# A change to a kernel

A Trainium2 kernel in Tile. Each change is traced through the code before it is run; then its result is given, and at the end why.

## The inputs

From the reference program:

~~~python
kernel_name = 'mk_gnn_resnorm_d2_gnn_r32_04fd47'
~~~

The reference program's inputs, by name, type and shape:

~~~text
x: float32 [3125, 128]
src: int32 [100000]
dst: int32 [100000]
edge_attr_16: float32 [100000, 16]
edge_type_4: int32 [100000]
L0_gnn_W: float32 [128, 128]
L0_gnn_b: float32 [128]
L1_gnn_rel_emb: float32 [4, 8]
L1_gnn_W_l: float32 [4, 128, 512]
L1_gnn_b_l: float32 [4, 512]
L1_gnn_W_r: float32 [4, 128, 512]
L1_gnn_b_r: float32 [4, 512]
L1_gnn_W_e: float32 [4, 24, 512]
L1_gnn_att: float32 [4, 4, 128]
L1_gnn_bias: float32 [4, 128]
L1_gnn_gate: float32 [4]
L1_gnn_g1: float32 [128]
L1_gnn_bt1: float32 [128]
L1_gnn_g2: float32 [128]
L1_gnn_bt2: float32 [128]
L1_gnn_Wf1: float32 [128, 256]
L1_gnn_bf1: float32 [256]
L1_gnn_Wf2: float32 [256, 128]
L1_gnn_bf2: float32 [128]
~~~

## The kernel

This version passes the check below. Parts that the changes do not touch are left out, as marked.

~~~python
from contextlib import ExitStack
import concourse.bass as bass
import concourse.tile as tile
from concourse import mybir
from concourse.bass import ds
from concourse.masks import make_identity
from concourse._compat import with_exitstack
F32 = mybir.dt.float32
I32 = mybir.dt.int32
U16 = mybir.dt.uint16
BF16 = mybir.dt.bfloat16
AF = mybir.ActivationFunctionType
OP = mybir.AluOpType
AX = mybir.AxisListType
ENG = mybir.EngineType
PSUM = bass.MemoryType.PSUM
DRAM = bass.MemoryType.DRAM
P = 128
N = 3125
E = 100000
F = 128
# ... lines 22 to 43 left out
def general(ctx: ExitStack, tc: tile.TileContext, a, out):
# ... lines 45 to 62 left out
    key_i = consts.tile([P, NTC * P], I32, name="key_i")
    rel_i = consts.tile([P, NTC * P], I32, name="rel_i")
# ... lines 65 to 67 left out
    last1_i = consts.tile([P, NK], I32, name="last1_i")
    last0_i = consts.tile([P, NBLK], I32, name="last0_i")
    with tc.tile_pool(name="srt", bufs=1) as srt, tc.tile_pool(name="srt2", bufs=3) as srt2, \
            tc.tile_pool(name="srtp", bufs=1, space=PSUM) as srtp:
        dst_i = srt.tile([EP, EJ], I32, name="dst_i")
        typ_i = srt.tile([EP, EJ], I32, name="typ_i")
        src_i = srt.tile([EP, EJ], I32, name="src_i")
# ... lines 75 to 85 left out
        lt_i = srt.tile([EP, EP], I32, name="lt_i")
# ... lines 87 to 103 left out
        for c in range(NCH):
# ... lines 105 to 109 left out
            nc.gpsimd.tensor_copy(pay[:, :, 0:1].bitcast(I32), src_i[:, cols].unsqueeze(2))
# ... lines 111 to 113 left out
        for c in range(NCH):
            for k in range(NK):
                junk = srt2.tile([EP, CJ], BF16, name="junk")
                nc.vector.tensor_scalar(junk, key_b[:, c * CJ:(c + 1) * CJ], float(k), 0.0,
                                        op0=OP.is_equal, op1=OP.add, accum_out=cnt[:, c, k:k + 1])
# ... lines 119 to 127 left out
        til_i = srt.tile([P, NK], I32, name="til_i")
# ... lines 129 to 151 left out
        nc.vector.tensor_reduce(til_b, til.rearrange("p (b r) -> p b r", r=R), AX.X, OP.add)
# ... lines 153 to 165 left out
        blk_i = srt.tile([P, NTC * P], I32, name="blk_i")
        nc.vector.tensor_scalar(blk_i, key_i, 2, None, op0=OP.logical_shift_right)
        nc.vector.tensor_scalar(rel_i, key_i, 3, None, op0=OP.bitwise_and)
        for keep, of in ((keep0, blk_i), (keep1, key_f)):
            nc.vector.memset(keep[:, 0:1], 0.0)
            nc.vector.tensor_tensor(keep[:, 1:], of[:, 1:], of[:, :NTC * P - 1], op=OP.is_equal)
        nc.vector.tensor_scalar(drop1, keep1, 1.0, 2.0 * BIG, op0=OP.subtract, op1=OP.mult)
        for c in range(NCH):
# ... lines 174 to 176 left out
            for k in range(NK):
                mask = srt2.tile([EP, CJ], U16, name="mask")
                nc.vector.tensor_scalar(mask, key_b[:, cols], float(k), None, op0=OP.is_equal)
# ... lines 180 to 183 left out
            pos_i = srt2.tile([EP, CJ], I32, name="pos_i", bufs=2)
            nc.vector.tensor_scalar(pos_i, pos, -1.0, None, op0=OP.add)
            tl_i = srt2.tile([EP, CJ], I32, name="tl_i", bufs=2)
            nc.vector.tensor_scalar(tl_i, pos_i, 7, None, op0=OP.logical_shift_right)
            nc.vector.tensor_scalar(pos_i, pos_i, P - 1, None, op0=OP.bitwise_and)
            idx = srt.tile([EP, CJ], I32, name=f"idx{c}")
# ... lines 190 to 199 left out
    def src_of(t):
        return bass.IndirectOffsetOnAxis(ap=sp[:, t, 0:1].bitcast(I32), axis=0)
    h_all = edges.tile([NB, NBLK, F], F32, name="h_all")
    with tc.tile_pool(name="l0c", bufs=1) as l0c, tc.tile_pool(name="l0", bufs=4) as l0, \
            tc.tile_pool(name="l0p", bufs=4, space=PSUM) as l0p:
# ... lines 205 to 214 left out
        accp = l0.tile([NB, F + 1], F32, name="acc0")
        nc.vector.memset(accp, 0.0)
        for t in range(NT):
# ... lines 218 to 221 left out
            s = l0.tile([P, NB], F32, name="s0")
            nc.vector.tensor_scalar(s, iota_nb, sp[:, t, 1:2], None, op0=OP.is_equal)
            ps = l0p.tile([NB, F + 1], F32, name="ps0")
            nc.tensor.matmul(ps, s, g, start=True, stop=True)
            acc = l0.tile([NB, F + 1], F32, name="acc0")
# ... lines 227 to 240 left out
    with tc.tile_pool(name="m0c", bufs=1) as m0c, tc.tile_pool(name="m0", bufs=3) as m0, \
            tc.tile_pool(name="m0p", bufs=2, space=PSUM) as m0p:
# ... lines 243 to 248 left out
        for b in range(NBLK):
            n = NB if b < NBLK - 1 else NLAST
            xb = m0.tile([NB, F], F32, name="xb")
            if n < NB:
                nc.vector.memset(xb, 0.0)
            nc.scalar.dma_start(xb[:n], a["x"][b * NB:b * NB + n, :])
            sb = m0.tile([NB, F + 1], F32, name="sb")
# ... lines 256 to 258 left out
            deg = m0.tile([NB, 1], F32, name="deg")
            nc.vector.tensor_scalar_max(deg, sb[:, F:F + 1], 1.0)
            nc.vector.reciprocal(deg, deg)
            mean = m0.tile([NB, F], F32, name="mean")
# ... lines 263 to 265 left out
            mt = m0.tile([F, NB], F32, name="mt")
# ... lines 267 to 269 left out
            y = m0.tile([NB, F], F32, name="y")
            nc.vector.tensor_add(y, yp, b0)
            e = m0.tile([NB, F], F32, name="e")
# ... lines 273 to 275 left out
            nc.vector.scalar_tensor_tensor(r_all[:, b], y, -1.0, xb, op0=OP.add, op1=OP.add)
            stats_of(m0, mv[:, b], r_all[:, b])
# ... lines 278 to 289 left out
    with tc.tile_pool(name="tbc", bufs=1) as tbc, tc.tile_pool(name="tb", bufs=2) as tb, \
            tc.tile_pool(name="tbp", bufs=2, space=PSUM) as tbp:
# ... lines 292 to 309 left out
        def with_att(w, n):
            for r in range(R):
                tmp = tb.tile([P, HC], F32, name="tmp")
                nc.vector.tensor_mul(tmp[:n], w[:, r, :HC], att[:n, r, :])
                nc.vector.tensor_reduce(w[:, r, HC:TW], tmp[:n].rearrange("p (h c) -> p h c", h=H),
                                        AX.X, OP.add)
# ... lines 316 to 336 left out
    with tc.tile_pool(name="at", bufs=3) as at, tc.tile_pool(name="atp", bufs=1, space=PSUM) as atp:
# ... lines 338 to 343 left out
        def stage_a(t):
# ... lines 345 to 355 left out
            nc.vector.tensor_scalar(d["sa"][:, :NB], iota_nb, sp[:, t, 1:2], None, op0=OP.is_equal)
# ... lines 357 to 415 left out
        def stage_f(t):
            d = T.pop(t)
# ... lines 418 to 420 left out
            dn = atp.tile([NB, H], F32, name="sm", bufs=2)
            nc.tensor.matmul(dn, d["sa"][:, :NB], d["p"], start=True, stop=True)
# ... lines 423 to 429 left out
            nc.vector.tensor_add(acc[:, HC:], acc[:, HC:], dn)
# ... lines 431 to 438 left out
    with tc.tile_pool(name="fc", bufs=1) as fc, tc.tile_pool(name="fw", bufs=1) as fw, \
            tc.tile_pool(name="fp", bufs=2, space=PSUM) as fp:
# ... lines 441 to 446 left out
        nc.vector.tensor_reduce(gm[:, 0:1], gw, AX.X, OP.max)
        nc.vector.tensor_scalar(gw, gw, gm[:, 0:1], None, op0=OP.subtract)
        nc.scalar.activation(gw, gw, AF.Exp)
        nc.vector.tensor_reduce(gm[:, 1:2], gw, AX.X, OP.add)
# ... lines 451 to 560 left out
TT = 784
# ... lines 562 to 565 left out
NQ = TT // 4
# ... lines 567 to 586 left out
def behind(b):
    return min(NQ, -(-int(TT * (P * (b + 1) / N) ** 0.5 + 6) // 4))
UD, ND, SHI = 72, 240, NB2
SEG = ((0, 52), (52, UD))
def counted(u):
    return 8 if u < 24 else 12 if u < SEG[0][1] else 16
# ... lines 593 to 596 left out
def gnn_kernel(ctx: ExitStack, tc: tile.TileContext, a, out):
    nc = tc.nc
    fp_ = ctx.enter_context(tc.tile_pool(name="flag", bufs=1))
    flag = fp_.tile([1, 1], I32, name="flag")
# ... lines 601 to 606 left out
def windows(ctx: ExitStack, tc: tile.TileContext, a, out, flag):
# ... lines 608 to 615 left out
    eat_d = dram.tile([NQ, 2 * DE, 512], F32, name="eat_d")
    lb_d = dram.tile([NQ // 4, P, 16 * H * R], F32, name="lb_d")
# ... lines 618 to 624 left out
    src_e = S["xli_e"] = cst.tile([P, TT], I32, name="src_e")
    typ_e = cst.tile([P, TT], BF16, name="typ_e")
    d0_i = S["d0_i"] = cst.tile([1, TT], I32, name="d0_i")
# ... lines 628 to 632 left out
    pid = cst.tile([P, 1], I32, name="pid")
    ir = cst.tile([P, R], F32, name="ir")
    attw = cst.tile([P, H, 2, WA], F32, name="attw")
    rv = cst.tile([P, NQ], F32, name="rv")
# ... lines 637 to 650 left out
    def onehot8(pool, g, w, ve=nc.vector):
        o = pool.tile([P, GT, w], F32, name="oh")
        ve.tensor_tensor(o, loc_e[:, g * GT:(g + 1) * GT].unsqueeze(2).to_broadcast([P, GT, w]),
                         iw[:, :w].unsqueeze(1).to_broadcast([P, GT, w]), op=OP.is_equal)
        return o
    def ints(pool, name, op, v, op2=None, v2=None):
        t = pool.tile([P, 1], I32, name=name)
# ... lines 658 to 662 left out
    with tc.tile_pool(name="l0c", bufs=1) as l0c:
        acc0 = l0c.tile([P, 2, NPW], F32, name="acc0")
        XG, TD = 24, 4 * UD
        xg = l0c.tile([P, XG, F + 1], F32, name="xg")
        nc.vector.memset(xg[:, :, F:], 1.0)
        dc_i = l0c.tile([1, UD + 1], I32, name="dc_i")
        ic = l0c.tile([P, 16 * SHI], BF16, name="ic")
# ... lines 670 to 673 left out
        with tc.tile_pool(name="pr", bufs=1) as pr, tc.tile_pool(name="prp", bufs=2, space=PSUM) as prp:
            n0 = (TC - 1) * TR * P
            full = (E - n0) // P
            def rows(name, key, pad, eng):
                t = pr.tile([TR, TC, P], I32, name=name)
# ... lines 679 to 697 left out
            icf = pr.tile([P, 16 * SHI], F32, name="icf")
            nc.gpsimd.iota(icf, pattern=[[1, 16 * SHI]], base=-200, channel_multiplier=0,
# ... lines 700 to 705 left out
            nc.vector.tensor_copy(ic, icf)
# ... lines 707 to 709 left out
            for t in range(TD, TD + XG):
# ... lines 711 to 713 left out
            for i, e in enumerate((0, P - 1)):
# ... lines 715 to 732 left out
            for i, k in enumerate((0, 2)):
# ... lines 734 to 748 left out
            f1 = pr.tile([1, UD], F32, name="f1")
            nc.vector.tensor_scalar_min(dc_i[:, :u1], rF4[:, :u1, 0], float(ND - 1))
            nc.vector.tensor_scalar(f1[:, u1:], rF4[:, u1:UD, 0], rF4[:, u1, 0:1], 0.0, op0=OP.subtract, op1=OP.max)
            nc.vector.tensor_scalar_min(dc_i[:, u1:UD], f1[:, u1:], float(ND - 1))
            nc.vector.tensor_scalar_min(dc_i[:, UD:], rF4[:, u1, 0:1], float(NP - ND))
# ... lines 754 to 761 left out
            nc.vector.tensor_tensor(k[:, :, 1:], dst[:, :, 1:], dst[:, :, :P - 1], op=OP.is_equal)
# ... lines 763 to 766 left out
            nc.vector.tensor_tensor(src, dst, dst[:, :, 0:1].to_broadcast([TR, TC, P]), op=OP.is_equal)
            nc.vector.tensor_tensor(f, src, nsr.unsqueeze(2).to_broadcast([TR, TC, P]), op=OP.mult)
            nc.vector.tensor_tensor(l, dst, dst[:, :, P - 1:].to_broadcast([TR, TC, P]), op=OP.is_equal)
# ... lines 770 to 772 left out
        with tc.tile_pool(name="m0c", bufs=1) as m0c, tc.tile_pool(name="l0", bufs=2) as l0, \
                tc.tile_pool(name="l0e", bufs=1) as l0e, tc.tile_pool(name="m0", bufs=2) as m0, \
                tc.tile_pool(name="l0p", bufs=1, space=PSUM) as l0p, \
                tc.tile_pool(name="m0p", bufs=1, space=PSUM) as m0p:
# ... lines 777 to 780 left out
            def bank():
                return l0p.tile([P, 4, P], F32, name="mp")
            we, attr = (m0.tile([P, HC], F32, name="xf") for _ in range(2))
            arow = l0e.tile([R * H, F], F32, name="arow")
# ... lines 785 to 792 left out
            ones = l0e.tile([P, P], F32, name="fones")
            nc.vector.memset(ones, 1.0)
            p2 = l0e.tile([P, 2], F32, name="p2")
            p1_ = ints(l0e, "p1_", OP.logical_shift_right, 1)
            for i in range(2):
                nc.vector.tensor_scalar(p2[:, i:i + 1], p1_, float(i), None, op0=OP.is_equal)
                nc.vector.tensor_scalar(two[:, i], ones, p2[:, i:i + 1], None, op0=OP.mult)
            cr = l0e.tile([DR + 1, R], F32, name="cr")
            nc.vector.memset(cr, 1.0)
            vt = l0e.tile([P, 4, H, R], F32, name="vt")
            i4 = l0e.tile([P, 4], F32, name="i4")
# ... lines 804 to 817 left out
            vd = l0e.tile([P, R, H], F32, name="vd")
            def edge_weights():
# ... lines 820 to 822 left out
                v2 = l0e.tile([P, H], F32, name="v2")
                ve.tensor_reduce(v2, attr.rearrange("p (h c) -> p h c", h=H), AX.X, OP.add)
# ... lines 825 to 840 left out
            def places():
                fbv = fb.rearrange("p (u i) -> p u i", i=4)
                ve.tensor_scalar(i4, iw[:, :4], p5, None, op0=OP.is_equal)
# ... lines 844 to 849 left out
            def halves(s, r, p0, row, n):
                d = {}
                def high():
                    d["hi"] = m0.tile([1, 2, XW], F32R, name="xh", bufs=3)
# ... lines 854 to 861 left out
            def linear_weights(s, r):
                d = {}
                def load():
                    d["at"] = m0.tile([P, HC], F32, name="xf")
                    sp.dma_start(d["at"], bcast(a["L1_gnn_att"][r], HC, P))
                    d["row"] = m0.tile([1, XW], F32, name="xlr", bufs=3)
                    sp.dma_start(d["row"][:, :HC], bcast(a["L1_gnn_b_l"][r], HC, 1))
                def fold():
                    for w in (wl[:, r], d["row"]):
                        n = w.shape[0]
                        tmp = m0.tile([P, HC], F32, name="tmp", bufs=1)
                        ve.tensor_mul(tmp[:n], w[:, :HC], d["at"][:n])
                        ve.tensor_reduce(w[:, HC:XW], tmp[:n].rearrange("p (h c) -> p h c", h=H), AX.X, OP.add)
# ... lines 875 to 878 left out
            def constant(s, r):
                d = {}
                def load():
                    cw = d["cw"] = m0.tile([P, HC], F32, name="xf")[:DR + 1]
                    sp.dma_start(cw[0:DR], a["L1_gnn_W_e"][r, DE:DE + DR, :])
                    sp.dma_start(cw[DR:DR + 1], bcast(a["L1_gnn_b_r"][r], HC, 1))
                def product():
                    cp = bank().rearrange("p a b -> p (a b)")[0:1]
                    pe.matmul(cp, cr[:, r:r + 1], d["cw"], start=True, stop=True)
                    d["row"] = m0.tile([1, XW], F32, name="xlr", bufs=3)
# ... lines 889 to 892 left out
            p5, p31 = ints(l0e, "p5", OP.logical_shift_right, 5), ints(l0e, "p31", OP.bitwise_and, 31)
# ... lines 894 to 899 left out
            def load_chunk(c):
                rows = erows[c] = l0e.tile([TR, P * DE], F32, name="earow")
# ... lines 902 to 915 left out
            def turn_chunk(c, k0):
                if k0 == 0:
                    ees[c] = l0.tile([P, TR, 2, DE], F32, name="ee")
# ... lines 919 to 927 left out
            NS = NQ - UD
            def turned_at(f):
                return 6 + f * (NS - 11) // (NQ // 4)
            def step_of(u):
                return turned_at(u // 4)
            load_chunk(0)
            sp.dma_start(fb, bcast(fl_d[2:3, :], TT, P))
            places()
            rmv, rqv = (x.rearrange("(g a b) x -> g a b x", a=2 if x is rm_d else 4, b=4 if x is rm_d else 2)
                        for x in (rm_d, rq_d))
            for k in range(2):
                at_step(8 + 2 * k, "sp", lambda k=k: sp.dma_start(rqv[:, :, k], rmv[:, k]))
            load_edge_weights()
            load_table_weights()
            for k0 in range(0, DE, 4):
                at_step(1 + k0 // 4, "ve", lambda k0=k0: turn_chunk(0, k0))
            def others(t):
                o = l0.tile([P, 16, R], BF16, name="tng")
                ve.tensor_tensor(o, typ_e[:, t:t + 16].unsqueeze(2).to_broadcast([P, 16, R]),
                                 ir.unsqueeze(1).to_broadcast([P, 16, R]), op=OP.is_equal)
                ve.tensor_scalar(o, o, 1.0, BIG, op0=OP.subtract, op1=OP.mult)
                return o
            for c in range(1, TC):
                at_step(step_of(QC * (c - 1) + 3), "sp", lambda c=c: load_chunk(c))
                for k0 in range(0, DE, 4):
                    at_step(step_of(QC * c) - 6 + k0 // 4, "ve", lambda c=c, k0=k0: turn_chunk(c, k0))
            X = {}
            def onehot4(u):
                o = X["oh", u] = l0.tile([P, 4, WA], F32, name="oh", bufs=3)
                ve.tensor_tensor(o, loc_e[:, 4 * u:4 * u + 4].unsqueeze(2).to_broadcast([P, 4, WA]),
                                 iw[:, :WA].unsqueeze(1).to_broadcast([P, 4, WA]), op=OP.is_equal)
            def turned(us):
                mp = bank()
                for j, u in enumerate(us):
                    c, i0 = u // QC, u * 4 % TR
                    pe.transpose(mp[:, j], ees[c][:, i0:i0 + 4].rearrange("p t s d -> p (t s d)"), ident)
                em = l0.tile([P, 4, P], F32R, name="emt", bufs=2)
                act.activation(em, mp, AF.Copy)
                X["emt", us[0]] = em
            def lin(us):
                em = X["emt", us[0]].bitcast(F32)
                ln = X["ln"] = m0p.tile([P, 4, 4, H * R], F32, name="mw")
                for j in range(4):
                    pe.matmul(ln[:, j], em[:, j], vt, start=True, stop=True)
            def lin_add(us):
                lb = X["lb"] = l0.tile([P, 16, H, R], F32, name="lb")
                tng = others(4 * us[0])
                ve.tensor_tensor(lb, X.pop("ln").rearrange("p j t (h r) -> p (j t) h r", r=R),
                                 tng.unsqueeze(2).to_broadcast([P, 16, H, R]), op=OP.add)
            def keep(us):
                sp.dma_start(lb_d[us[0] // 4], X.pop("lb").rearrange("p t h r -> p (t h r)"))
                em = X.pop(("emt", us[0])).bitcast(F32)
                for j, u in enumerate(us):
                    sp.dma_start(eat_d[u].rearrange("x (t e) -> t x e", t=4), em[:, j])
            def sums0(u):
                o = X.pop(("oh", u))
                sg = l0p.tile([P, F + 1], F32, name="sg")
                for i in range(4):
                    t = 4 * u + i
                    pe.matmul(sg[i * WA:(i + 1) * WA], o[:, i], xg[:, t % XG], start=True, stop=True)
                    if t + XG < TT:
                        gather(t + XG)
                X["sg", u] = sg
            def out_copy(u):
                g = X["sgs", u] = l0.tile([P, F + 1], F32, name="sgs")
                act.activation(g, X.pop(("sg", u)), AF.Copy)
            def spread0(u):
                q = X["ohq", u] = l0.tile([P, WQ], F32, name="ohq")
                ve.tensor_scalar(q, iw[:, :WQ], rv[:, u:u + 1], None, op0=OP.is_equal)
            def out0(u):
                g, q = X.pop(("sgs", u)), X.pop(("ohq", u))
                fb_ = l0p.tile([P, HC], F32, name="fo")
                for _ in range(6):
                    pe.matmul(fb_[:, 2 * WQ:2 * WQ + 12 * SHI], il, ic[:, :12 * SHI], start=True, stop=True)
                fo = X["fo", u] = fb_[:, :2 * WQ].rearrange("p (a b) -> p a b", a=2)
                pe.matmul(fo[:, 0], g[:, :F], q, start=True, stop=True)
                pe.matmul(fo[:, 1], g[:, F:].to_broadcast([P, P]), q, start=True, stop=True)
            def add0(u):
                n = node(4 * u, ENG.DVE)
                ve.tensor_tensor(acc0[:, :, ds(n, WQ)], acc0[:, :, ds(n, WQ)], X.pop(("fo", u)), op=OP.add)
# ... lines 1008 to 1035 stand in the diff
                v = A[:, :, ds(n, counted(u))]
# ... lines 1037 to 1043 stand in the diff
                return xb
            def counted_sums(g, k):
                if k == 0:
                    X["dn"] = l0p.tile([P, 2, ND], F32, name="dn")
# ... lines 1048 to 1054 stand in the diff
                    n = 0 if g == 0 else nc.values_load(
                        dc_i[0:1, UD:], engines=[ENG.DVE], min_val=0, max_val=NP - ND,
                        skip_runtime_bounds_check_because="a node's number, bounded")
                    v = acc0[:, :, ds(n, ND)] if g else acc0[:, :, :ND]
                    ve.tensor_tensor(v, v, X.pop("dn"), op=OP.add)
            def x_load(k):
                X["xc", k] = x_block(k, None)
            def clear():
                ve.memset(A[:, :12], 0.0)
                act.activation(A[:, 12:], A[:, 12:], AF.Copy, scale=0.0)
            C0, C2 = 3, []
            for g, (u0, u1) in enumerate(SEG):
                for u in range(u0, u1):
                    at_step(C0 + (u - u0) * 3 // 4, "count", u)
                C1 = C0 + (u1 - 1 - u0) * 3 // 4 + 2
                for k in range(SHI):
                    at_step(C1 + k // 2 - 1, "sp", lambda k=k: x_load(k))
                    at_step(C1 + k // 2, "ve", lambda g=g, k=k: counted_sums(g, k))
                C2.append(C1 + SHI // 2 + 1)
                C0 = C2[-1] + 1
            at_step(C2[0], "ve", clear)
            at_step(1, "ve", count_columns)
            xl_v = xl_d.rearrange("(b p r) w -> b p r w", p=P, r=R)
            xr_v = xr_d.rearrange("(b p r s) w -> b p r (s w)", p=P, r=R, s=2)
            def block(b, s):
                n = min(P, N - b * P)
                d = {}
                def new(name, shape, bufs=3, dt=F32):
                    d[name] = m0.tile(shape, dt, name=name, bufs=bufs)
                    return d[name]
                def early():
                    d["xb"] = x_block(b, s)
                def take():
                    if "xb" not in d:
                        early()
                    ve.tensor_copy(new("me", [P, 2, P], 2), acc0[:, :, b * P:(b + 1) * P])
                def mean():
                    mw = m0p.tile([P, F + 1], F32, name="mw")
                    pe.matmul(mw[:, :F], d["me"][:, 0], w0, start=True, stop=True)
                    pe.matmul(mw[:, F:], d["me"][0:1, 1], ones[0:1, 0:1], start=True, stop=True)
                    dg = new("dg", [P, 1])
                    ve.tensor_scalar_max(dg, mw[:, F:], 1.0)
                    ve.reciprocal(dg, dg)
                    z = new("z0", [P, F])
                    ve.scalar_tensor_tensor(z, mw[:, :F], dg, b0, op0=OP.mult, op1=OP.add)
                    ve.tensor_scalar_min(new("ng", [P, F], 2), z, 0.0)
                    ve.tensor_scalar(z, z, 0.0, -1.0, op0=OP.max, op1=OP.add)
                    ve.tensor_add(z, z, d["xb"])
                def stats():
                    z = d["z0"]
                    ve.tensor_add(z, z, d["ng"])
                    st = m0.tile([P, 6], F32, name="bst")
                    ve.bn_stats(st, z)
                    mv = new("mv", [P, 2])
                    ve.bn_aggr(mv, st)
                    ve.tensor_scalar(mv[:, 1:2], mv[:, 1:2], EPS, None, op0=OP.add)
                def scaled():
                    mv = d["mv"]
                    ve.reciprocal(mv[:, 1:2], mv[:, 1:2])
                    ve.tensor_scalar(new("y0", [P, F]), d["z0"], mv[:, 0:1], mv[:, 1:2],
                                     op0=OP.subtract, op1=OP.mult)
                def turn():
                    sp.dma_start(h_d[b], d["y0"])
                    htp = m0p.tile([P, F], F32, name="mw")
                    pe.transpose(htp, d["y0"], ident)
                    act.activation(new("ht", [P, F], 2), htp, AF.Copy)
                def tables():
                    xa = m0p.tile([P, R, H], F32, name="mw")
                    pe.matmul(xa, two[:, 0], cbl[:, :, HC:], start=True, stop=False)
                    pe.matmul(xa, d["ht"], wl[:, :, HC:], start=False, stop=True)
                    for r in range(R):
                        xp, xq = (m0p.tile([P, HC], F32, name="xp", bufs=3) for _ in range(2))
                        for o, w, i, c in ((xq, wr[:, r], 1, cbl[:, r, :HC]), (xp, wl[:, r, :HC], 0, cbl[:, r, :HC])):
                            pe.matmul(o, two[:, i], c, start=True, stop=False)
                            pe.matmul(o, d["ht"], w, start=False, stop=True)
                        xl = d["xl", r] = m0.tile([P, XW], F32, name="xlr", bufs=3)
                        xh = d["xh", r] = m0.tile([P, 2, HC], F32R, name="xh", bufs=3)
                        act.activation(xl[:, :HC], xp, AF.Copy)
                        act.activation(xl[:, HC:], xa[:, r], AF.Copy)
                        d["xq", r] = xq
                def half(r):
                    if r == 0:
                        sp.dma_start(ht_d[:, b * P:(b + 1) * P], d["ht"])
                    xh = d["xh", r]
                    sp.dma_start(xl_v[b][:, r], d["xl", r])
                    ve.tensor_copy(xh[:, 0], d["xq", r])
                    ve.tensor_sub(xh[:, 1], d["xq", r], xh[:, 0].bitcast(F32))
                    sp.dma_start(xr_v[b][:, r], xh.bitcast(F32).rearrange("p s w -> p (s w)"))
                if b >= NB2 - 5:
                    at_step(s - 2, "sp", early)
                k = ((0, 0, 1, 1, 2, 2, 2, 2) if b >= NB2 - 3 else (0, 1, 2, 2, 3, 3, 4, 4) if b == NB2 - 4 else
                     (0, 1, 2, 2, 3, 4, 5, 5) if b == NB2 - 5 else range(8))
                for i, (eng, f) in enumerate((
                        ("ve", take), ("ve", mean),
                        ("act", lambda: act.activation(d["ng"], d["ng"], AF.Exp)), ("ve", stats),
                        ("act", lambda: act.activation(d["mv"][:, 1:2], d["mv"][:, 1:2], AF.Sqrt)),
                        ("ve", scaled), ("ve", turn), ("burst", tables))):
                    at_step(s + k[i], eng, f)
                for r in range(R):
                    at_step(s + k[7] + 1, "half", lambda r=r: half(r))
            for b in range(NB2):
                block(b, max(behind(b) - UD, C2[0] if b == 0 else C2[1] + 4 * (b - 1) if b < 4 else 0))
            at_step(NS, "ve", rows_of_sources)
# ... lines 1158 to 1168 stand in the diff
                for us in edges:
                    turned(us)
                halves_ = jobs.pop((s, "half"), [])
                if halves_:
                    halves_.pop(0)()
                if u + 1 < NQ:
                    onehot4(u + 1)
                if halves_:
                    halves_.pop(0)()
                if u < NQ:
# ... lines 1179 to 1196 stand in the diff
                    for f in jobs.pop((s, e), []):
                        f()
                if u < NQ:
                    sums0(u)
                for f in jobs.pop((s, "burst"), []):
                    f()
                for us in edges:
                    keep(us)
    acc1 = ctx.enter_context(tc.tile_pool(name="ac1", bufs=1)).tile([P, NPW], F32, name="acc1")
    nc.gpsimd.memset(acc1[:, NP:], 0.0)
    nc.scalar.dma_start(acc1[:, :NP], ht_d)
    with tc.tile_pool(name="ac", bufs=1) as ac, tc.tile_pool(name="at", bufs=2) as at, \
            tc.tile_pool(name="atp", bufs=1, space=PSUM) as atp:
        p16 = ints(ac, "p16", OP.bitwise_and, 15)
        p64 = ac.tile([P, 1], F32, name="p64")
        pn, pr_ = ints(ac, "pn", OP.logical_shift_right, 3), ints(ac, "pr", OP.logical_shift_right, 1, OP.bitwise_and, 3)
        nc.vector.scalar_tensor_tensor(p64, pr_, 32.0, pn, op0=OP.mult, op1=OP.add)
        pm = ac.tile([P, 1], F32, name="pm")
        nc.vector.tensor_scalar(pm, ints(ac, "pe", OP.logical_shift_right, 5), -32.0, -15.5, op0=OP.mult, op1=OP.add)
        p4, pi = ints(ac, "p4", OP.bitwise_and, 3), ints(ac, "pi", OP.logical_shift_right, 5)
        pu = ints(ac, "pu", OP.logical_shift_right, 2, OP.bitwise_and, 4)
        ph = ints(ac, "ph", OP.logical_shift_right, 2, OP.bitwise_and, 3)
        pq = ac.tile([P, 1], F32, name="pq")
        nc.vector.tensor_add(pq, pi, pu)
        pqh = ac.tile([P, 1], F32, name="pqh")
        nc.vector.scalar_tensor_tensor(pqh, pq, float(H), ph, op0=OP.mult, op1=OP.add)
        def sel(name, n, f):
            t = ac.tile([P, n], F32, name=name)
            nc.vector.tensor_scalar(t, iw[:, :n], f, None, op0=OP.is_equal)
            return t
        hrsel, qm, rsum, rsel = sel("hrsel", 16, p16), sel("qm", GT, pq), sel("rsum", 32, pqh), sel("rsel", R, p4)
        four = ac.tile([P, P], F32R, name="four")
        for r in range(R):
            nc.vector.tensor_copy(four[:, r * 2 * DE:(r + 1) * 2 * DE], ident[:, :2 * DE])
        NE = 3
        ers = ac.tile([P, NE, 512], F32R, name="ers")
        nc.gpsimd.memset(ers[32:64].bitcast(F32), 0.0)
        nc.gpsimd.memset(ers[64:].bitcast(F32), 0.0)
        rhos = ac.tile([P, 2, 2 * GT], F32, name="rhos")
        nc.vector.memset(rhos, 0.0)
        tps = atp.tile([16, P], F32, name="row", bufs=2)
        nc.tensor.transpose(tps, hrsel, ident)
        hrT = ac.tile([P, P], F32, name="hrT")
        nc.vector.memset(hrT, 0.0)
        nc.vector.tensor_copy(hrT[:16], tps)
        gw = ac.tile([P, R], F32, name="gw")
        nc.scalar.dma_start(gw, bcast(a["L1_gnn_gate"], R, P))
        gs = ac.tile([P, 2], F32, name="gs")
        nc.vector.tensor_reduce(gs[:, 0:1], gw, AX.X, OP.max)
        nc.vector.tensor_scalar(gw, gw, gs[:, 0:1], None, op0=OP.subtract)
        nc.scalar.activation(gw, gw, AF.Exp)
        nc.vector.tensor_reduce(gs[:, 1:2], gw, AX.X, OP.add)
        nc.vector.reciprocal(gs[:, 1:2], gs[:, 1:2])
        nc.vector.tensor_scalar(gw, gw, gs[:, 1:2], None, op0=OP.mult)
        gj = ac.tile([P, R], F32, name="gj")
        nc.vector.tensor_mul(gj, gw, rsel)
        gwr = ac.tile([P, 1], F32, name="gwr")
        nc.vector.tensor_reduce(gwr, gj, AX.X, OP.add)
        nc.vector.tensor_scalar(gwr, gwr, 1.0 / H, None, op0=OP.mult)
        bt_ = ac.tile([P, R], F32, name="bt_")
        sb = a["L1_gnn_bias"]
        with nc.allow_non_contiguous_dma(reason="512 values"):
            nc.scalar.dma_start(bt_, bass.AP(tensor=sb.tensor, offset=sb.offset, ap=[[1, F], [F, R]]))
        nc.vector.tensor_mul(bt_, bt_, gw)
        gbt = ac.tile([P, 1], F32, name="gbt")
        nc.vector.tensor_reduce(gbt, bt_, AX.X, OP.add)
        nc.vector.tensor_scalar(acc1[:, :NP], acc1[:, :NP], gbt, None, op0=OP.add)
        rf, rl, rs = (at.tile([P, 4, XW], F32, name="xl", bufs=10).rearrange("p a b -> p (a b)") for _ in range(3))
        nc.sync.dma_start(rf[:16, :2 * TT], bass.AP(tensor=fl_d.tensor, offset=fl_d.offset, ap=[[0, 16], [1, 2 * TT]]))
        rF, rL = (rf[:16, i * TT:(i + 1) * TT] for i in range(2))
        rF4, rL4 = (x[0:1].rearrange("p (u i) -> p u i", i=4) for x in (rF, rL))
        lk = rl[:16, :2 * TT].rearrange("p (t i) -> p t i", i=2)
        nc.vector.memset(lk[:, 0, 0:1], 0.0)
        nc.vector.tensor_tensor(lk[:, 1:, 0], rF[:, 1:], rL[:, :TT - 1], op=OP.is_equal)
        nc.vector.tensor_tensor(lk[:, :, 1], rF, rL, op=OP.is_equal)
        lkf = rl[:16, :2 * TT]
        nc.vector.tensor_scalar(S["tb"][:, :2 * TT], lkf, 1.0, BIG, op0=OP.subtract, op1=OP.mult)
        nc.vector.memset(S["tb"][:, 2 * TT:], -BIG)
        nc.vector.tensor_copy(S["tk"], lkf)
        nsv = S["ns2"].rearrange("p (t i) -> p t i", i=2)
        nc.vector.memset(nsv[:, :, 1], 1.0)
        nc.vector.tensor_scalar(nsv[:, :, 0], lk[:, :, 1], -1.0, 1.0, op0=OP.mult, op1=OP.add)
        sj, thr = rs[0:1, :TT], rs[0:1, TT:TT + NQ]
        nc.vector.memset(thr, 0.0)
        for b in range(NB2):
            if behind(b) < NQ:
                nc.vector.memset(thr[:, behind(b):behind(b) + 1], float(P * (b + 1)))
        def count(j, n):
            nc.vector.tensor_reduce(bad[0:1, j:j + 1], sj[:, :n], AX.X, OP.add)
        for j, (w, x, y) in enumerate((
# ... lines 1287 to 1291 left out
        for u0, u1, j in ((0, 24, 8), (24, SEG[0][1], 9)):
            nc.vector.scalar_tensor_tensor(sj[:, :u1 - u0], rF4[:, u0:u1, 0], float(counted(u0) - 1),
                                           rL4[:, u0:u1, 3], op0=OP.add, op1=OP.is_lt)
            count(j, u1 - u0)
        t1, t2 = 4 * SEG[0][1], 4 * UD
        nc.vector.tensor_scalar(bad[0:1, 10:11], rL[0:1, t1 - 1:t1], float(ND - 1), None, op0=OP.is_gt)
        nc.vector.tensor_scalar(bad[0:1, 11:12], rL[0:1, t2 - 1:t2], rF[0:1, t1:t1 + 1], float(ND - 1),
                                op0=OP.subtract, op1=OP.is_gt)
        nc.vector.tensor_scalar(bad[0:1, 12:13], rF[0:1, t1:t1 + 1], float(NP - ND), None, op0=OP.is_gt)
# ... lines 1301 to 1306 left out
        nc.vector.tensor_tensor(sj[:, :NQ], rF4[:, :, 0], thr, op=OP.is_lt)
        count(7, NQ)
# ... lines 1309 to 1313 left out
        nc.vector.tensor_reduce(bs, bp, AX.X, OP.add)
# ... lines 1315 to 1325 left out
        pe, ve, act, pool, sp = (Ordered(tc, e) for e in (nc.tensor, nc.vector, nc.scalar, nc.gpsimd, nc.sync))
# ... lines 1327 to 1359 left out
        def onehots(u):
            d = Q[u]
            d["oh"] = at.tile([P, 512], F32R, name="oht", bufs=2)
            ve.tensor_scalar(d["oh"], d["sg"], p64, None, op0=OP.is_equal)
# ... lines 1364 to 1500 left out
        def joined3(g):
# ... lines 1502 to 1506 left out
            ve.tensor_reduce(r2, rq.rearrange("p q i -> p i q"), AX.X, OP.add)
# ... lines 1508 to 1531 left out
        def spread(u):
            d = Q[u]
            d["ohq"] = at.tile([P, WQ], F32, name="ohq")
            ve.tensor_scalar(d["ohq"], iw[:, :WQ], rv[:, u:u + 1], None, op0=OP.is_equal)
# ... lines 1536 to 1542 left out
        def add_sums(u):
            fo = Q.pop(u)["fo"]
# ... lines 1545 to 1551 left out
        def zr(u, h):
            if 0 <= u < NQ:
                z_of(u, h)
                relu(u, h)
        for s in range(-2, NQ + LATE + 2):
            u = s - 1
            part(load_codes, s, -2, 1, NQ)
            part(load_rows, s, -2, 1, NQ)
            part(load, s, 0, 1, NQ)
            part(distance, s, 0, 1, NQ)
            part(spread, s, LATE, 1, NQ)
            part(joined4, s, 8, 2, NGR)
            part(alphas, s, 4, 2, NGR)
            part(onehots, s, 0, 1, NQ)
            zr(u, 0)
            zr(u, 1)
            for h in range(H):
                if 0 <= u - 1 < NQ:
                    score(u - 1, h)
            part(ends_p, s, 4, 2, NGR)
            part(sums, s, LATE, 1, NQ)
# ... lines 1573 to 1578 left out
            part(repeated, s, 0, 1, NQ)
            part(masked, s, 0, 1, NQ)
            part(sums_out, s, LATE, 1, NQ)
# ... lines 1582 to 1587 left out
            part(linear, s, 1, 1, NQ)
            part(add_sums_p, s, LATE, 1, NQ)
            part(add_sums, s, LATE, 1, NQ)
            part(joined4_p, s, 7, 2, NGR)
    with tc.tile_pool(name="fc", bufs=1) as fc, tc.tile_pool(name="fw", bufs=3) as fw, \
            tc.tile_pool(name="fp", bufs=2, space=PSUM) as fp:
# ... lines 1594 to 1627 left out
        for bs_ in QS:
            tp = fp.tile([P, 4, F], F32, name="hm", bufs=3)
            for i, b in enumerate(bs_):
                nc.tensor.transpose(tp[:, i], acc1[:, b * P:(b + 1) * P], ident)
            for i, b in enumerate(bs_):
# ... lines 1633 to 1635 left out
        for bs_ in QS:
            nb = len(bs_)
            tp = fp.tile([F, 4, P], F32, name="hm", bufs=3)
            for i, b in enumerate(bs_):
# ... lines 1640 to 1652 left out
            for i, b in enumerate(bs_):
# ... lines 1654 to 1660 left out
            for i, b in enumerate(bs_):
# ... lines 1662 to 1672 left out
        for bs_ in QS:
            o = fw.tile([P, 4, F], F32, name="o")
            for i, b in enumerate(bs_):
# ... lines 1676 to 1703 left out
~~~

## The check

Each version is built for the chip and then run in the instruction-level simulator with its race detector on. The run must end, and the outputs must be finite and agree with the reference within bounds. A version can fail by a data race, a semaphore race, a deadlock, NaN or inf, wrong values, a read of memory that it has not written, or a refusal by the build. The simulator fills memory that was never written with NaN and refuses most reads of bytes that still belong to an earlier tile. Tile gives a tile its slot at its first write; tiles of one tag take their slots in the order in which the code first writes them, while other ready work may be reordered; a deadlock over slots is found when the kernel is built.

## Change 1, to the kernel above

~~~diff
--- before.py
+++ after.py
@@ -1008,28 +1008,31 @@
             A = l0e.tile([P, SHI, ND + 16], F32, name="A")
             lo_f = l0e.tile([P, TD], F32, name="lo_f")
             c_f = l0e.tile([P, TD], F32, name="c_f")
-            tmp_i = l0e.tile([P, TD], I32, name="tmp_i")
+            tmp_i = A.rearrange("p s n -> p (s n)")[:, :TD].bitcast(I32)
             def count_columns():
-                ve.memset(A, 0.0)
                 ve.tensor_scalar(tmp_i, src_e[:, :TD], P - 1, None, op0=OP.bitwise_and)
                 ve.tensor_copy(lo_f, tmp_i)
                 ve.tensor_scalar(tmp_i, src_e[:, :TD], 7, None, op0=OP.logical_shift_right)
                 ve.tensor_copy(c_f, tmp_i)
+                ve.memset(A, 0.0)
                 for u0, u1 in ((0, 24), (24, SEG[0][1]), SEG[1]):
                     c = c_f[:, 4 * u0:4 * u1]
                     ve.tensor_scalar(c, c, float(counted(u0)), -200.0, op0=OP.mult, op1=OP.add)
                 ve.tensor_add(c_f, c_f, loc_e[:, :TD])
             def count(u):
-                w = counted(u)
-                cn = l0p.tile([P, SHI, w], F32, name="dn")
+                n = SHI * counted(u)
                 for i in range(4):
                     t = 4 * u + i
-                    ol = l0.tile([P, P], BF16, name="ol", bufs=4)
+                    ol = l0.tile([P, P], BF16, name="ol", bufs=8)
                     ve.tensor_scalar(ol, il, lo_f[:, t:t + 1], None, op0=OP.is_equal)
-                    oc = l0.tile([P, SHI * w], BF16, name="oc", bufs=4)
-                    ve.tensor_scalar(oc, ic[:, :SHI * w], c_f[:, t:t + 1], None, op0=OP.is_equal)
+                    oc = l0.tile([P, n], BF16, name="oc", bufs=8)
+                    ve.tensor_scalar(oc, ic[:, :n], c_f[:, t:t + 1], None, op0=OP.is_equal)
+                    X["oc", t] = ol, oc
+            def count_out(u):
+                cn = X["cn", u] = l0p.tile([P, SHI, counted(u)], F32, name="dn")
+                for i in range(4):
+                    ol, oc = X.pop(("oc", 4 * u + i))
                     pe.matmul(cn.rearrange("p a b -> p (a b)"), ol, oc, start=(i == 0), stop=(i == 3))
-                X["cn", u] = cn
             def count_add(u):
                 n = nc.values_load(dc_i[0:1, u:u + 1], engines=[ENG.DVE], min_val=0, max_val=ND - 1,
                                    skip_runtime_bounds_check_because="a node's number, bounded")
@@ -1037,7 +1040,7 @@
                 ve.tensor_tensor(v, v, X.pop(("cn", u)), op=OP.add)
             def x_block(b, s):
                 n = min(P, N - b * P)
-                xb = m0.tile([P, F], F32, name="xb", bufs=7)
+                xb = m0.tile([P, F], F32, name="xb", bufs=6)
                 if n < P:
                     ve.memset(xb, 0.0)
                 sp.dma_start(xb[:n], a["x"][b * P:b * P + n, :])
@@ -1048,7 +1051,7 @@
                 pe.matmul(X["dn"][:, 0], X.pop(("xc", k)), A[:, k, :ND], start=(k == 0), stop=False,
                           skip_group_check=True)
                 if k == SHI - 2:
-                    X["as"] = l0e.tile([P, ND], F32, name="as")
+                    X["as"] = m0.tile([P, ND], F32, name="xlr", bufs=3)
                     ve.tensor_reduce(X["as"], A[:, :, :ND].rearrange("p s n -> p n s"), AX.X, OP.add)
                 if k == SHI - 1:
                     pe.matmul(X["dn"][:, 1], ones, X.pop("as"), start=False, stop=True, skip_group_check=True)
@@ -1158,11 +1161,14 @@
             for f in range(NQ // 4):
                 at_step(turned_at(f), "edges", range(4 * f, 4 * f + 4))
             last = max(s for s, _ in jobs)
+            made = []
             onehot4(UD)
             for s in range(last + 1):
                 u = UD + s
                 for f in jobs.pop((s, "sp"), []):
                     f()
+                if made:
+                    count_out(made[0])
                 if UD < u <= NQ:
                     out_copy(u - 1)
                 edges = jobs.pop((s, "edges"), [])
@@ -1179,18 +1185,22 @@
                     spread0(u)
                 for f in halves_:
                     f()
+                for v in made[:1]:
+                    count_add(v)
                 if UD < u <= NQ:
                     out0(u - 1)
+                for v in made[1:]:
+                    count_out(v)
                 for us in edges:
                     lin(us)
                 counts = jobs.pop((s, "count"), [])
-                for i, v in enumerate(counts):
+                for v in counts:
                     count(v)
-                    if i == 0 and UD < u <= NQ:
-                        add0(u - 1)
+                if UD < u <= NQ:
+                    add0(u - 1)
+                for v in made[1:]:
                     count_add(v)
-                if UD < u <= NQ and not counts:
-                    add0(u - 1)
+                made = counts
                 for us in edges:
                     lin_add(us)
                 for e in ("act", "ve"):
~~~

### Trace

1. The diff, hunk by hunk.
- Hunk 1a: `tmp_i` becomes an I32 view of the first TD = 288 elements of `A`; `memset(A, 0.0)` moves behind the four instructions that use `tmp_i`.
- Hunk 1b: `count` is split. It keeps the DVE one-hots (tags `ol` and `oc`, bufs 4 to 8). The new `count_out` holds the PSUM tile of tag `dn` and the four matmuls.
- Hunk 2: tag `xb`, bufs 7 to 6.
- Hunk 3: `X["as"]` moves from pool `l0e` to tag `xlr` of `m0` (bufs 3), shape [P, 240].
- Hunks 4 and 5: a list `made` delays `count_out` and `count_add` by one step; `add0` follows all `count` calls.

2. The `tmp_i` view. Is anything read before it is written? `tensor_scalar(tmp_i, src_e..., bitwise_and)` writes 1152 bytes per partition, and `tensor_copy(lo_f, tmp_i)` reads exactly those. The shift repeats the pattern into `c_f`. `memset(A, 0.0)` then covers all of `A`, the integers included. Both dtypes are 4 bytes and the offset is 0. All five accesses go through one tile's history, so Tile orders them. The first `count_add` finds zeros.

3. The count schedule. Segment 0 has `C0` = 3 and step 3 + u·3//4: u = 0, 1 at step 3, u = 2 at 4, u = 3 at 5, u = 4, 5 at 6, u = 51 at 41. So `C1` = 43, and `counted_sums(0, k)` starts at step 43. With SHI = 25 (3125/128 rounded up; NB2 is not printed), k = 23 is at step 54, k = 24 at 55, and `C2[0]` = 56. Segment 1 has `C0` = 57, u = 71 at step 71, `C1` = 73, k = 23 at 84, k = 24 at 85, `C2[1]` = 86.

4. Does the delayed add land before `A` is read? `count_out(51)` and `count_add(51)` are written at step 42; `A[:, 0, :ND]` is first read at step 43. For segment 1 the last add is at step 72 and the read at 73. `clear` is at step 56 and the first add of segment 1 at step 58. `count_columns` at step 1 precedes `count(0)` at step 3. Every unit is added once: `made[:1]` and `made[1:]` together cover the list, which holds at most two.

5. Tag `dn` in PSUM (pool bufs 1). Step 4 writes `count_out(0)`, `count_add(0)`, `count_out(1)`, `count(2)`, `add0`, `count_add(1)`. The second tile needs the slot that `count_add(0)` frees, and that add needs only the first tile and `A`. The `dn` of `counted_sums` lives from step 43 to 55 and from 73 to 85, after the adds at 42 and 72 and before `count_out(52)` at 58. Each group starts with `start=(i == 0)` in a bank it holds alone. No cycle forms on this tag.

6. Tags `ol` and `oc` at 8. Step 3 writes 8 tiles of each, and step 4 reads all 8 before `count(2)` writes four more. Step 6 reads the four of u = 3 before writing eight. The peak is 8, which equals the slots.

7. Space. `oc` is at most 25·16·2 = 800 bytes and `ol` 256, so four more of each add 4224 bytes. Removed are `tmp_i` (1152), `as` (960) and one `xb` (512). The net growth is 1600 bytes per partition. The total cannot be formed, because several pool lines are left out. `xlr` is sized by XW > HC = 512 floats, so 240 fit.

8. Tag `xlr` at 3 slots. Who holds it at steps 54–55 and 84–85? `tables` writes four `xl` tiles in the burst of step s+7, and the `half` stores free them at step s+8. The fourth takes its slot after the store of the first, which waits on the two ACT copies and stands behind the earlier `sp` instructions. Block 0 has s = max(behind(0) − 72, 56); behind(0) = ceil(164/4) = 41, so s = 56 and its tables are at 63. Block 1 has s = 86. `as` is written at 54 and read at 55, and again at 84 and 85; no block holds `xlr` then. The steps of `linear_weights` and `constant` are left out.

9. Tag `xb` at 6, the `x_load` stream. `x_load(k)` is at step C1 + k//2 − 1 and its matmul one step later. Step 42 loads k = 0, 1; step 43 loads 2, 3 and then reads 0, 1. Four are live in written order. Block 0's `xb` is written at 56 and read by `mean` at 57. Six slots suffice here.

10. Tag `xb`, the blocks. Starts are s = behind(b) − 72, with behind(b) = ceil(int(784·sqrt(128(b+1)/3125) + 6)/4).
- b = 1, 2, 3: 86, 90, 94.
- b = 4: int(360.8) = 360, behind 90, s = 18. b = 5: 394, 99, s = 27. b = 6: 425, 107, s = 35.

These blocks would `take` from `acc0` before the counted sums of steps 55 and 85. Those sums cover nodes below 240 and 240 nodes from `rF[208]`. With rF ≈ 3125·(208/784)² ≈ 220 that range ends near 460, under 512. This agrees with the special case `b < 4`.

11. Blocks do overlap the two windows of step 8, so its last claim was wrong. Further starts: b = 7 gives int(454.8), behind 114, s = 42; b = 8: 482, 121, 49; b = 9: 507, 127, 55; b = 13: 599, 150, 78; b = 14: 620, 155, 83; b = 12: 578, 145, 73. Tables fall at s+7: 49, 56, 62 and 80, 85, 90.
- First window: block 7 frees `xlr` at step 50, and block 8 writes in the burst of 56, after `as` is read at 55.
- Second window: block 12 frees at 81. Block 13's `tables` is in the burst of step 85, and `counted_sums(1, 24)` is in the "ve" jobs of step 85, written earlier.

`as` is therefore first written at 84 with the slots free. Its reader `matmul(X["dn"][:, 1], ones, as)` needs only `ones`, `as` and the `dn` slot already held. The suspicion closes on the corrected numbers.

12. `xb` again with those blocks. A block's `xb` is written in `take` at step s and last read in `mean` at s+1. Block 7 adds one tile at steps 42–43, block 8 at 49–50, and blocks 12, 13 and 14 at 73, 78 and 83. At step 50 the order is loads k = 16, 17 while 14, 15 and block 8's tile are live, which makes five. The late blocks start at b = 20: 733, 184, s = 112; b = 21: 750, 188, 116; b = 22: 766, 192, 120; b = 23: 783, 196, 124; b = 24: capped at 196, 124. With `early` at s − 2, blocks 23 and 24 hold two tiles at steps 122–124. The peak of five stays below six.

13. Neighbours on DVE and PE. `count_out(made[0])` now sits ahead of `turned` on PE and depends on one-hots from the step before. `count_add(made[0])` precedes `out0`, which uses tag `fo`, freed by `add0` of the previous step. `values_load` from `dc_i` is unchanged. Every dependence points backwards in written order, and all semaphores are generated by Tile.

14. Weighing. The printed lines show no certain fault. The possible ones rank as follows: a refusal for space from 1600 more bytes against an unknown total, then a slot cycle on `xlr` with the unprinted weight steps. The riskiest new access is `as` on `xlr` at steps 84–85, closed by its reader in the "ve" jobs coming before `jobs.pop((s, "burst"))`. The version is expected to pass.

Verdict before the run: it passes the check (chance of passing: 77 in 100).

### Result

The version passed the check. It also gave the right result on a Trainium2 chip.

## Why change 1 passed

A near version deadlocked:

~~~text
DeadlockException: Deadlock detected!
Tile mw_2426 (needed by I-2427, InstMatmult from kernel.py::579) is waiting for a slot of tag 'mw' (without tag= or offset=, a tile's tag is its name) of pool 'm0p' (bufs=1); all of that tag's slots are held by mw_2376.
Tile oc_2411 (needed by I-2412, InstTensorScalarPtr from kernel.py::579) is waiting for a slot of tag 'oc' (without tag= or offset=, a tile's tag is its name) of pool 'l0' (bufs=7); all of that tag's slots are held by oc_2383, oc_2387, oc_2391, oc_2395, oc_2399, oc_2403, oc_2407.
If the tiles on a line above must be live at the same time, raise bufs= for their tag or give some of them another tag.
[cut]
~~~

From that version to this one:

~~~diff
--- before.py
+++ after.py
@@ -1026,5 +1026,5 @@
                     ol = l0.tile([P, P], BF16, name="ol", bufs=8)
                     ve.tensor_scalar(ol, il, lo_f[:, t:t + 1], None, op0=OP.is_equal)
-                    oc = l0.tile([P, n], BF16, name="oc", bufs=7)
+                    oc = l0.tile([P, n], BF16, name="oc", bufs=8)
                     ve.tensor_scalar(oc, ic[:, :n], c_f[:, t:t + 1], None, op0=OP.is_equal)
                     X["oc", t] = ol, oc
@@ -1052,5 +1052,5 @@
                           skip_group_check=True)
                 if k == SHI - 2:
-                    X["as"] = l0e.tile([P, ND], F32, name="as")
+                    X["as"] = m0.tile([P, ND], F32, name="xlr", bufs=3)
                     ve.tensor_reduce(X["as"], A[:, :, :ND].rearrange("p s n -> p n s"), AX.X, OP.add)
                 if k == SHI - 1:
~~~

The tightest place is tag `oc`. The change splits `count` from `count_out`, so the one-hots written in one step are read only in the next. Units 0 and 1 both land on step 3 (`C0 + (u - u0) * 3 // 4`), as do 4 and 5 on step 6. Such a step writes 2 × 4 = 8 `oc` tiles before any matmul reads one. The line `oc = l0.tile([P, n], BF16, name="oc", bufs=8)` covers exactly that peak. Both `count_out` calls of the next step are written before its `count(v)`, so the peak never exceeds 8.

The rule comes from the code and the message: tiles live together need as many slots.

With `bufs=7`, `oc_2411` waits while seven tiles, `oc_2383` to `oc_2407`, hold every slot. The message also shows `mw_2426` waiting on `mw_2376`. The holder is likely `ln` from `lin`, freed by `lin_add`, which is written on DVE after the stalled one-hot. The waiter is likely a block's `mw` on PE, ahead of the next `count_out`. Step 24 fits: two counts, an edges job and `turn` of block 4. The message does not name this pair. Tile found that cycle while building, so no program came of it.

The trace in hindsight. The forecast was right. Step 6 decided it: peak 8, slots 8. Step 14 ranked space first and called `as` on `xlr` the riskiest new access; the zero margin lay on `ol` and `oc`.

False steps:
- Step 5, "needs only the first tile and `A`": `count_add` also loads `dc_i`.
- Step 8, "no block holds `xlr` then": block 13 writes `xl` at step 85; step 11 corrected this.
- Step 13, "Every dependence points backwards in written order": the fourth `xl` of `tables` (3 slots) waits for a store written one step later.

SHI = 25 was inferred, and step 10's 220 was an estimate. Steps 7 and 8 rested on left-out lines. The pass settles the doubts on space and on the weight steps sharing `xlr`.

To carry over. When a change moves the reader of a tagged tile into a later step, count the tiles live together in the fullest step (here two units of four) and compare that count with `bufs`. One slot short can close a cycle through another tag with a single slot, as `mw` did here.
